# A change to a kernel

A Trainium2 kernel in raw Bass. Each change is traced through the code before it is run; then its result is given, and at the end why.

## The inputs

From the reference program:

~~~python
kernel_name = 'mk_adj_resnorm_d2_adj_r2_87d675'
~~~

The reference program's inputs, by name, type and shape:

~~~text
x: float32 [8, 1024, 128]
adj: int32 [1024, 1024]
L0_gnn_Wq: float32 [128, 128]
L0_gnn_bq: float32 [128]
L0_gnn_Wk: float32 [128, 128]
L0_gnn_bk: float32 [128]
L0_gnn_Wv: float32 [128, 128]
L0_gnn_bv: float32 [128]
L0_gnn_Wo: float32 [128, 128]
L0_gnn_bo: float32 [128]
L0_gnn_gamma: float32 [128]
L0_gnn_beta: float32 [128]
L1_gnn_W: float32 [128, 128]
L1_gnn_a: float32 [256, 1]
~~~

## The kernel

This version passes the check below.

~~~python
import math
from contextlib import ExitStack
import numpy as np
import concourse.bass as bass
from concourse import mybir
F32 = mybir.dt.float32
F32R = mybir.dt.float32r
BF16 = mybir.dt.bfloat16
U8 = mybir.dt.uint8
I32 = mybir.dt.int32
ALU = mybir.AluOpType
ACT = mybir.ActivationFunctionType
AX = mybir.AxisListType
P = 128
HEADS = 4
SCORE_CLIP = 10.0
NEG_SLOPE = 0.2
LN_EPS = 1e-5
TINY = 1e-30
NEG_BIG = -1e30
def build(nc, x, adj, Wq, bq, Wk, bk, Wv, bv, Wo, bo, gamma, beta, W1, a1, out):
    B, N, F = x.shape
    assert F == P and N % P == 0
    NT = N // P
    DH = F // HEADS
    HALF = 512
    NH = N // HALF
    Q = 4
    NQ = N // Q
    assert NT * Q == DH and NT == 8
    SCALE = 1.0 / math.sqrt(DH)
    LO = float(np.exp(np.float32(-SCORE_CLIP)))
    HI = float(np.exp(np.float32(SCORE_CLIP)))
    E_SLOTS = 3
    LAG = 2
    P_SLOTS = 2 * HEADS
    SEL_ROWS = NT * Q * P // N
    EARLY = 4
    STACKS = 8 * HEADS
    CUT = 6
    GROUPS = ((0, 1), (2, 3), (4, 5), (6, 7))
    with ExitStack() as ctx:
        def sb(name, shape, dt=F32):
            return ctx.enter_context(nc.sbuf_tensor(name, shape, dt))
        def sem(name):
            return ctx.enter_context(nc.semaphore(name))
        ident = sb("ident", [P, P])
        ident_bf = sb("ident_bf", [P, P], BF16)
        ones32 = sb("ones32", [P, DH])
        one_hot = sb("one_hot", [P, 2 * DH - 1])
        sel = sb("sel", [P, NT * Q, P], F32R)
        quad_first = sb("quad_first", [P, 1])
        w1_nat = sb("w1_nat", [P, F])
        w_t = sb("w_t", [P, 5, F])
        bias_col = sb("bias_col", [P, 3])
        rows = sb("rows", [P, 3, F])
        a_sb = sb("a_sb", [P, 2])
        wa = sb("wa", [P, 2])
        eps_col = sb("eps_col", [P, 1])
        lo_col = sb("lo_col", [P, 1])
        clip_t = sb("clip_t", [P, NT, N])
        keep_t = sb("keep_t", [P, NT, N], U8)
        bias_n = sb("bias_n", [P, NT, N], BF16)
        x_sb = sb("x_sb", [P, NT, F])
        xT = sb("xT", [P, N])
        k_st = sb("k_st", [P, HEADS, N], F32R)
        q_st = sb("q_st", [P, HEADS, N], F32R)
        v_sb = sb("v_sb", [P, NT, F])
        e_sb = sb("e_sb", [P, E_SLOTS, N])
        p_sb = sb("p_sb", [P, P_SLOTS, N])
        u_sb = sb("u_sb", [P, NT, N])
        r_sb = sb("r_sb", [P, NQ])
        r_part = sb("r_part", [P, 2, 2, NQ], F32R)
        x1 = sb("x1", [P, NT, F])
        stats = sb("stats", [P, NT, 6])
        halves = sb("halves", [P, 4, NT])
        mean = sb("mean", [P, NT])
        f_var = sb("f_var", [P, NT])
        ln_var = sb("ln_var", [P, NT])
        rstd_col = sb("rstd_col", [P, NT])
        sd_col = sb("sd_col", [P, NT, 2])
        row_max = sb("row_max", [P, NT])
        m_col = sb("m_col", [P, NT])
        u_cols = sb("u_cols", [P, 2, NT])
        d_slope = sb("d_slope", [P, NT])
        m_tmp = sb("m_tmp", [P, NT])
        den = sb("den", [P, NT])
        shift_col = m_tmp
        q_hi = u_sb[:, 0, :].bitcast(F32R)
        q_lo = u_sb[:, 1, :].bitcast(F32R)
        k_hi = u_sb[:, 2, :].bitcast(F32R)
        k_lo = u_sb[:, 3, :].bitcast(F32R)
        adj_i = [(u_sb if t < 4 else p_sb)[:, 4 + t % 4, :].bitcast(I32) for t in range(NT)]
        adj_bf = [[p_sb[:, 2 * n + m, 0:N // 2].bitcast(BF16) for m in range(2)] for n in range(2)]
        sel_flat = clip_t[:, 0:SEL_ROWS, :]
        w_nat = [xT[:, n * F:(n + 1) * F] for n in range(4)] + [w1_nat[:]]
        x1T = u_sb[:, 4, :]
        wh = u_sb[:, 5, :]
        parts = [p_sb[:, n, :] for n in range(len(GROUPS))]
        xb = p_sb[:, 4, :]
        x_beta = p_sb[:, 5, :]
        y0 = p_sb[:, 6, :]
        g0 = p_sb[:, 7, :]
        z0 = p_sb[:, 0, :]
        hT = u_sb[:, 4, :]
        h_exp = u_sb[:, 5, :]
        h1 = u_sb[:, 6, :]
        den_sb = u_sb[:, 7, :]
        z1 = u_sb[:, 7, :]
        out_sb = u_sb[:, 7, :]
        ps = [ctx.enter_context(nc.psum_tensor(f"ps{n}", [P, N], F32)) for n in range(2)]
        ps_u = ctx.enter_context(nc.psum_tensor("ps_u", [P, N], F32))
        ps_rest = ctx.enter_context(nc.psum_tensor("ps_rest", [P, N], F32))
        ps_sum = ps_rest[:, 0:HALF]
        ps_small = ps_rest[:, HALF:N]
        def adj_t(m, t):
            return ps[m][:, t % 2 * HALF:(t % 2 + 1) * HALF].bitcast(BF16)
        chunk_sums = (ps_sum[:, 0:NQ], ps_small[:, 0:NQ])
        w_loaded = sem("w_loaded")
        b_loaded = sem("b_loaded")
        adj_loaded = [sem(f"adj_loaded{t}") for t in range(NT)]
        ident_ready = sem("ident_ready")
        memsets = sem("memsets")
        consts = sem("consts")
        sel_ready = sem("sel_ready")
        adj_cmp = sem("adj_cmp")
        adj_ps = sem("adj_ps")
        adj_used = sem("adj_used")
        wT_ps = sem("wT_ps")
        wT_ready = sem("wT_ready")
        wa_ps = sem("wa_ps")
        wa_ready = sem("wa_ready")
        bo_ready = sem("bo_ready")
        x_loaded = sem("x_loaded")
        xT_ps = sem("xT_ps")
        xT_ready = sem("xT_ready")
        q_ps = sem("q_ps")
        k_ps = sem("k_ps")
        v_ps = sem("v_ps")
        hi_ready = sem("hi_ready")
        lo_ready = sem("lo_ready")
        v_ready = sem("v_ready")
        stacked = sem("stacked")
        scores_ready = sem("scores_ready")
        exp_ready = sem("exp_ready")
        probs_ready = sem("probs_ready")
        u_ready = sem("u_ready")
        u_saved = sem("u_saved")
        sums_done = sem("sums_done")
        r_chain = sem("r_chain")
        r_split = sem("r_split")
        r_ps = sem("r_ps")
        u_scaled = sem("u_scaled")
        added = sem("added")
        o_ps = sem("o_ps")
        xb_ready = sem("xb_ready")
        var_ready = sem("var_ready")
        rstd_ready = sem("rstd_ready")
        act_chain = sem("act_chain")
        dve_chain = sem("dve_chain")
        shift_ready = sem("shift_ready")
        x1_ready = sem("x1_ready")
        x1_more = sem("x1_more")
        x1T_ps = sem("x1T_ps")
        x1T_ready = sem("x1T_ready")
        wh_ps = sem("wh_ps")
        drow_ps = sem("drow_ps")
        sd_ps = sem("sd_ps")
        wh_ready = sem("wh_ready")
        m_ready = sem("m_ready")
        mrow_ps = sem("mrow_ps")
        slope_ready = sem("slope_ready")
        shifted = sem("shifted")
        exp1_ready = sem("exp1_ready")
        probs1_ready = sem("probs1_ready")
        h_ps = sem("h_ps")
        hT_ready = sem("hT_ready")
        den_ready = sem("den_ready")
        den_ps = sem("den_ps")
        hp_ps = sem("hp_ps")
        den_inv = sem("den_inv")
        h1_ready = sem("h1_ready")
        elu_exp = sem("elu_exp")
        out_ready = sem("out_ready")
        out_stored = sem("out_stored")
        ADDS = sum(len(g) - 1 for g in GROUPS) + 1
        DVE_CHAIN = 22
        ACT_CHAIN = 4
        def adds_before(j):
            return sum(1 for g in GROUPS for c in g[1:] if c < j)
        TAIL_PE = {4: "turn", 6: "den"}
        TAIL_ACT = {3: "save", 7: "divide", 9: "elu", 19: "rstd"}
        TAIL_DVE = {3: "den", 7: "inverse", 9: "residual", 11: "elu", 13: "stats0", 15: "stats1",
                    17: "variance", 21: "out0", 23: "out1"}
        MAX_TILES = (range(0, 6), range(6, NT))
        block = ctx.enter_context(nc.Block())
        @block.sync
        def _(sp):
            sp.dma_start(x_sb[:], x[0].rearrange("(t p) f -> p t f", p=P)).then_inc(x_loaded, 16)
            for n, w in enumerate((Wq, Wk, Wv, Wo, W1)):
                sp.dma_start(w_nat[n], w).then_inc(w_loaded, 16)
            for t in range(NT // 2):
                sp.dma_start(adj_i[t], adj[t * P:(t + 1) * P, :]).then_inc(adj_loaded[t], 16)
            def stack(i):
                for n, (hi, lo, st, low) in enumerate(((q_hi, q_lo, q_st, (0, 1, 0, 1)),
                                                       (k_hi, k_lo, k_st, (0, 0, 1, 1)))):
                    for part, src, done in ((0, hi, hi_ready), (1, lo, lo_ready)):
                        sp.wait_ge(done, i * 2 + n + 1)
                        for quad in range(4):
                            if low[quad] == part:
                                for h in range(HEADS):
                                    sp.dma_start(st[quad * DH:(quad + 1) * DH, h, :].bitcast(F32),
                                                 src[h * DH:(h + 1) * DH, :].bitcast(F32)
                                                 ).then_inc(stacked, 16)
            def batch(i, last):
                if not last:
                    sp.wait_ge(xb_ready, i * 2 + 2)
                    sp.dma_start(x_sb[:], x[bass.ds(i + 1, 1)].rearrange("a (t p) f -> p (a t) f", p=P)
                                 ).then_inc(x_loaded, 16)
                    stack(i + 1)
                sp.wait_ge(out_ready, i + 1)
                sp.dma_start(out[bass.ds(i, 1)].rearrange("a (t p) f -> p (a t) f", p=P),
                             out_sb.rearrange("p (t f) -> p t f", f=F)).then_inc(out_stored, 16)
            stack(0)
            with sp.Fori(0, B - 1) as i:
                batch(i, False)
            batch(B - 1, True)
            sp.wait_ge(out_stored, 16 * B + 16)
        @block.gpsimd
        def _(pool):
            pool.memset(ident[:], 0.0).then_inc(memsets, 1)
            pool.memset(ident_bf[:], 0.0).then_inc(memsets, 1)
            pool.wait_ge(memsets, 2)
            for m in (ident, ident_bf):
                pool.affine_select(out=m[:], in_=m[:], compare_op=ALU.not_equal, fill=1.0, base=0,
                                   pattern=[[-1, P]], channel_multiplier=1).then_inc(ident_ready, 1)
            pool.memset(eps_col[:], LN_EPS).then_inc(consts, 1)
            pool.memset(lo_col[:], LO).then_inc(consts, 1)
            pool.memset(ones32[:], 1.0).then_inc(consts, 1)
            pool.memset(quad_first[:], 0.0).then_inc(memsets, 1)
            pool.memset(one_hot[:], 0.0).then_inc(memsets, 1)
            pool.memset(sel_flat, 0.0).then_inc(memsets, 1)
            pool.wait_ge(memsets, 5)
            pool.memset(one_hot[:, DH - 1:DH], 1.0).then_inc(consts, 1)
            sel_v = sel_flat.rearrange("p a (k h d) -> p (a k) h d", h=HEADS, d=DH)
            pool.affine_select(out=sel_v, in_=sel_v, compare_op=ALU.not_equal, fill=1.0, base=0,
                               pattern=[[-1, NT * Q], [-DH, HEADS], [0, DH]], channel_multiplier=1
                               ).then_inc(consts, 1)
            for h in range(HEADS):
                pool.wait_ge(consts, 5 + h)
                pool.memset(quad_first[h * DH:h * DH + 1, :], 1.0).then_inc(consts, 1)
            pool.wait_ge(bo_ready, 1)
            def batch(i):
                pool.wait_ge(x_loaded, i * 16 + 16)
                pool.wait_ge(u_ready, (i + 1) * NT * NH)
                for dst, row in ((xb, 0), (x_beta, 2)):
                    pool.tensor_tensor(dst.rearrange("p (t f) -> p t f", f=F), x_sb[:],
                                       rows[:, row:row + 1, :].broadcast_to([P, NT, F]), ALU.add
                                       ).then_inc(xb_ready, 1)
            with pool.Fori(0, B) as i:
                batch(i)
        @block.scalar
        def _(act):
            for n, b in enumerate((bq, bk, bv)):
                act.dma_start(bias_col[:, n:n + 1], b.rearrange("(p o) -> p o", o=1)).then_inc(b_loaded, 16)
            for n, b in enumerate((bo, gamma, beta)):
                act.dma_start(rows[:, n, :], b.rearrange("(o f) -> o f", o=1).broadcast_to([P, F])
                              ).then_inc(b_loaded, 16)
            act.dma_start(a_sb[:, 0:1], a1[0:P, :]).then_inc(b_loaded, 16)
            act.dma_start(a_sb[:, 1:2], a1[P:2 * P, :]).then_inc(out_stored, 16)
            for t in range(NT // 2, NT):
                act.dma_start(adj_i[t], adj[t * P:(t + 1) * P, :]).then_inc(adj_loaded[t], 16)
            act.preload_act_table_set("natural_log_exp_and_others")
            act.wait_ge(wT_ps, 1)
            act.activation(w_t[:, 0:4, :].rearrange("p a f -> p (a f)"), ps_u[:, 0:4 * F], ACT.Copy
                           ).then_inc(wT_ready, 1)
            act.activation(w_t[:, 4, :], ps_u[:, 4 * F:5 * F], ACT.Copy).then_inc(wT_ready, 1)
            def rstd_of(i, k, step):
                act.wait_ge(var_ready, i * 3 + k + 1)
                act.activation(ln_var[:], f_var[:], ACT.Ln, bias=eps_col[:], scale=1.0 / F
                               ).then_inc(act_chain, 1)
                act.wait_ge(act_chain, i * ACT_CHAIN + step)
                act.activation(rstd_col[:], ln_var[:], ACT.Exp, scale=-0.5).then_inc(rstd_ready, 1)
            def save_xT(i):
                act.wait_ge(xT_ps, i + 1)
                act.activation(xT[:], ps[0][:], ACT.Copy).then_inc(xT_ready, 1)
            def high_parts(i):
                act.wait_ge(q_ps, i + 1)
                act.activation(q_hi, ps[1][:], ACT.Identity, bias=bias_col[:, 0:1]).then_inc(hi_ready, 1)
                act.wait_ge(k_ps, i + 1)
                act.activation(k_hi, ps[0][:], ACT.Identity, bias=bias_col[:, 1:2]).then_inc(hi_ready, 1)
            def save_v(i):
                act.wait_ge(v_ps, i + 1)
                act.activation(v_sb[:].rearrange("p t f -> p (t f)"), ps_u[:], ACT.Copy
                               ).then_inc(v_ready, 1)
            def first_layer(i, tail):
                def save_u(j, half):
                    act.wait_ge(u_ready, i * NT * NH + j * NH + half + 1)
                    if half == 0:
                        if j == 0:
                            act.wait_ge(stacked, i * STACKS * 16 + STACKS * 16)
                        elif j == 5 and tail:
                            act.wait_ge(out_ready, i)
                        elif j == NT - 1:
                            act.wait_ge(out_stored, i * 16 + 16)
                    act.activation(u_sb[:, j, half * HALF:(half + 1) * HALF],
                                   ps_u[:, half * HALF:(half + 1) * HALF], ACT.Copy).then_inc(u_saved, 1)
                for g in range(NT * HEADS):
                    act.wait_ge(scores_ready, i * NT * HEADS + g + 1)
                    if g >= E_SLOTS:
                        act.wait_ge(probs_ready, i * NT * HEADS + g - E_SLOTS + 1)
                    elif tail:
                        act.wait_ge(probs1_ready, i * NT - (NT - 1 - g) % E_SLOTS)
                    act.activation(e_sb[:, g % E_SLOTS, :], ps[g % 2][:], ACT.Exp, scale=SCALE
                                   ).then_inc(exp_ready, 1)
                    if tail and g in TAIL_ACT:
                        second_end(i - 1, TAIL_ACT[g])
                    j, half = divmod(g - 2 * HEADS - LAG + 1, HEADS)
                    if j >= 0 and half < NH:
                        save_u(j, half)
                saved = max(0, NT * HEADS - 2 * HEADS - LAG + 1)
                for j in range(NT):
                    for half in range(NH):
                        if j * HEADS + half >= saved:
                            save_u(j, half)
            def layers(i, last):
                if not last:
                    save_xT(i + 1)
                rstd_of(i, 0, 1)
                if not last:
                    high_parts(i + 1)
                    save_v(i + 1)
                rstd_of(i, 1, 2)
                act.wait_ge(shift_ready, i + 1)
                for t in range(NT // 2, NT):
                    ins = act.activation(x1[:, t, :], z0[:, t * P:(t + 1) * P], ACT.Identity,
                                         bias=shift_col[:, t:t + 1], scale=rstd_col[:, t:t + 1])
                ins.then_inc(x1_more, 1)
                for half in range(NH):
                    s = slice(half * HALF, (half + 1) * HALF)
                    act.wait_ge(x1T_ps, i * 2 + half + 1)
                    act.activation(x1T[:, s], ps_u[:, s], ACT.Copy).then_inc(x1T_ready, 1)
                act.wait_ge(wh_ps, i + 1)
                act.activation(wh, ps[1][:], ACT.Copy).then_inc(wh_ready, 1)
                def exp1(t):
                    act.wait_ge(shifted, i * NT + t + 1)
                    act.activation(e_sb[:, t % E_SLOTS, :], e_sb[:, t % E_SLOTS, :], ACT.Exp
                                   ).then_inc(exp1_ready, 1)
                for t in range(NT):
                    if t >= E_SLOTS:
                        act.wait_ge(probs1_ready, i * NT + t - E_SLOTS + 1)
                    for n, which in enumerate(((0, HALF), (HALF, N)) if t == 0 else ((0, N),)):
                        s = slice(*which)
                        if t == 0:
                            act.wait_ge(mrow_ps, i * 3 + n + 1)
                        ins = act.activation(e_sb[:, t % E_SLOTS, s], ps[0][:, s], ACT.Identity,
                                             bias=d_slope[:, t:t + 1])
                    ins.then_inc(slope_ready, 1)
                    if t:
                        exp1(t - 1)
                exp1(NT - 1)
            def second_end(i, step):
                if step == "save":
                    act.wait_ge(h_ps, i * 2 + 2)
                    act.activation(hT, ps_u[:], ACT.Copy).then_inc(hT_ready, 1)
                elif step == "divide":
                    act.wait_ge(hp_ps, i + 1)
                    act.wait_ge(den_inv, i + 1)
                    for t in range(NT):
                        ins = act.activation(h1[:, t * P:(t + 1) * P], ps_u[:, t * P:(t + 1) * P],
                                             ACT.Identity, scale=den[:, t:t + 1])
                    ins.then_inc(h1_ready, 1)
                elif step == "elu":
                    act.wait_ge(h1_ready, i + 1)
                    act.activation(h_exp, h1, ACT.Relu, scale=-1.0).then_inc(act_chain, 1)
                    act.wait_ge(act_chain, i * ACT_CHAIN + 3)
                    act.activation(h_exp, h_exp, ACT.Exp, scale=-1.0).then_inc(elu_exp, 1)
                elif step == "rstd":
                    rstd_of(i, 2, 4)
            save_xT(0)
            act.wait_ge(b_loaded, 7 * 16)
            high_parts(0)
            save_v(0)
            act.wait_ge(consts, 5 + HEADS)
            act.activation(sel[:].rearrange("p k m -> p (k m)"),
                           sel_flat.rearrange("p a c -> p (a c)"), ACT.Copy).then_inc(sel_ready, 1)
            act.wait_ge(sel_ready, 1)
            for t in range(NT):
                q = slice(t * P, (t + 1) * P)
                for m, dst, bias, scale in ((0, clip_t, lo_col[:], HI), (1, keep_t, 0.0, 255.0)):
                    act.wait_ge(adj_ps, 2 * t + m + 1)
                    act.activation(dst[:, :, q], adj_t(m, t).rearrange("p (c q) -> p c q", q=P),
                                   ACT.Identity, bias=bias, scale=scale).then_inc(adj_used, 1)
            first_layer(0, False)
            with act.Fori(0, B - 1) as i:
                layers(i, False)
                first_layer(i + 1, True)
            layers(B - 1, True)
            for step in TAIL_ACT.values():
                second_end(B - 1, step)
        @block.tensor
        def _(pe):
            pe.wait_ge(ident_ready, 2)
            pe.wait_ge(w_loaded, 5 * 16)
            for n in range(5):
                mm = pe.transpose(ps_u[:, n * F:(n + 1) * F], w_nat[n], ident[:])
            mm.then_inc(wT_ps, 1)
            def queries_keys(i):
                pe.wait_ge(x_loaded, i * 16 + 16)
                for t in range(NT):
                    mm = pe.transpose(ps[0][:, t * P:(t + 1) * P], x_sb[:, t, :], ident[:])
                mm.then_inc(xT_ps, 1)
                if isinstance(i, int) and i == 0:
                    pe.wait_ge(wT_ready, 2)
                pe.wait_ge(xT_ready, i + 1)
                for n, (dst, done) in enumerate(((ps[1], q_ps), (ps[0], k_ps))):
                    for half in range(NH):
                        s = slice(half * HALF, (half + 1) * HALF)
                        mm = pe.matmul(dst[:, s], w_t[:, n, :], xT[:, s], start=True, stop=True)
                    mm.then_inc(done, 1)
            def values(i):
                for t in range(NT):
                    mm = pe.matmul(ps_u[:, t * P:(t + 1) * P], xT[:, t * P:(t + 1) * P], w_t[:, 2, :],
                                   start=True, stop=True)
                mm.then_inc(v_ps, 1)
            def scores(i, j, h, tail):
                g = j * HEADS + h
                if g == 0:
                    if tail:
                        pe.wait_ge(slope_ready, i * NT)
                    else:
                        pe.wait_ge(lo_ready, i * 2 + 2)
                    pe.wait_ge(stacked, i * STACKS * 16 + STACKS * 16)
                elif g == 1:
                    if tail:
                        pe.wait_ge(shifted, i * NT)
                else:
                    pe.wait_ge(exp_ready, i * NT * HEADS + g - 1)
                for half in range(NH):
                    s = slice(half * HALF, (half + 1) * HALF)
                    mm = pe.matmul(ps[g % 2][:, s], k_st[:, h, j * P:(j + 1) * P], q_st[:, h, s],
                                   start=True, stop=True)
                mm.then_inc(scores_ready, 1)
            def first_layer(i, tail):
                def probs(j, h):
                    return p_sb[:, (j * HEADS + h) % P_SLOTS, :]
                def times_v(j, half):
                    if j:
                        pe.wait_ge(u_saved, i * NT * NH + (j - 1) * NH + half + 1)
                    elif half == 0:
                        pe.wait_ge(v_ready, i + 1)
                        if tail:
                            pe.wait_ge(h1_ready, i)
                    s = slice(half * HALF, (half + 1) * HALF)
                    for h in range(HEADS):
                        d = slice(h * DH, (h + 1) * DH)
                        mm = pe.matmul(ps_u[d, s], v_sb[:, j, d], probs(j, h)[:, s], start=True, stop=True)
                    mm.then_inc(u_ready, 1)
                def sums(j, quarters):
                    if quarters[0] == 0:
                        pe.wait_ge(probs_ready, i * NT * HEADS + (j + 1) * HEADS)
                    for c in quarters:
                        k = j * Q + c
                        for h in range(HEADS):
                            mm = pe.matmul(chunk_sums[j >= CUT][h * DH:(h + 1) * DH, :],
                                           one_hot[:, DH - 1 - k:2 * DH - 1 - k],
                                           probs(j, h)[:, c * NQ:(c + 1) * NQ],
                                           start=(k in (0, CUT * Q)), stop=(k in (CUT * Q - 1, NT * Q - 1)),
                                           skip_group_check=True)
                    if k in (CUT * Q - 1, NT * Q - 1):
                        mm.then_inc(sums_done, 1)
                for g in range(EARLY if tail else 0, NT * HEADS + HEADS + LAG, 2):
                    if g < NT * HEADS:
                        for n in (g, g + 1):
                            scores(i, n // HEADS, n % HEADS, tail)
                    if tail and g in TAIL_PE:
                        second_end(i - 1, TAIL_PE[g])
                    for n in (g, g + 1):
                        j, piece = divmod(n - HEADS - LAG, HEADS)
                        if j == NT - 1 and piece % 2 == 0:
                            if piece == 0:
                                pe.wait_ge(r_split, i * 2 + 1)
                                pe.wait_ge(exp_ready, (i + 1) * NT * HEADS)
                                for k in range(3):
                                    inverse_sums(i, k)
                            else:
                                inverse_sums(i, 3)
                        if j >= 0 and piece < 2:
                            sums(j, (2 * piece, 2 * piece + 1))
                        elif j >= 0:
                            times_v(j, piece - 2)
            def inverse_sums(i, j):
                if j == 0:
                    pe.wait_ge(sel_ready, 1)
                if j == CUT:
                    pe.wait_ge(r_split, i * 2 + 2)
                if j >= 2:
                    pe.wait_ge(u_scaled, i * NT + j - 1)
                for c in range(Q):
                    for n in range(2):
                        mm = pe.matmul(ps[j % 2][:, c * NQ:(c + 1) * NQ], sel[:, j * Q + c, :],
                                       r_part[:, int(j >= CUT), n, :], start=(n == 0), stop=(n == 1))
                mm.then_inc(r_ps, 1)
            def layers(i, last):
                def project(n, half):
                    j = GROUPS[n][-1]
                    final = n == len(GROUPS) - 1
                    if half == 0 and n == 0:
                        pe.wait_ge(u_saved, (i + 1) * NT * NH)
                    if half == 0 or final:
                        pe.wait_ge(added, i * ADDS + adds_before(j + 1) + (half if final else 0))
                    for t in range(half * NT // 2, (half + 1) * NT // 2):
                        mm = pe.matmul(ps_u[:, t * P:(t + 1) * P], parts[n][:, t * P:(t + 1) * P],
                                       w_t[:, 3, :], start=(n == 0 and t == half * NT // 2),
                                       stop=final, skip_group_check=True)
                    if final:
                        mm.then_inc(o_ps, 1)
                for j in range(4, NT):
                    inverse_sums(i, j)
                    for n, half in ((n, half) for n in range(len(GROUPS) - 1) for half in range(2)):
                        if j == min(GROUPS[n][-1] + 3 + half, NT - 1):
                            project(n, half)
                project(len(GROUPS) - 1, 0)
                project(len(GROUPS) - 1, 1)
                if not last:
                    queries_keys(i + 1)
                    pe.wait_ge(var_ready, i * 3 + 1)
                    values(i + 1)
                if not last:
                    pe.wait_ge(v_ready, i + 2)
                for half in range(NH):
                    pe.wait_ge((x1_ready, x1_more)[half], i + 1)
                    for t in range(half * NT // 2, (half + 1) * NT // 2):
                        mm = pe.transpose(ps_u[:, t * P:(t + 1) * P], x1[:, t, :], ident[:])
                    mm.then_inc(x1T_ps, 1)
                pe.wait_ge(wa_ready, 1)
                for half in range(NH):
                    pe.wait_ge(x1T_ready, i * 2 + half + 1)
                    s = slice(half * HALF, (half + 1) * HALF)
                    mm = pe.matmul(ps_rest[:, s], wa[:, 1:2].broadcast_to([P, P]), x1T[:, s],
                                   start=True, stop=True)
                mm.then_inc(drow_ps, 1)
                if not last:
                    pe.wait_ge(lo_ready, i * 2 + 4)
                for t in range(NT):
                    mm = pe.matmul(ps[0][:, 2 * t:2 * t + 2], x1T[:, t * P:(t + 1) * P], wa[:],
                                   start=True, stop=True)
                mm.then_inc(sd_ps, 1)
                for t in range(NT):
                    mm = pe.matmul(ps[1][:, t * P:(t + 1) * P], x1T[:, t * P:(t + 1) * P], w1_nat[:],
                                   start=True, stop=True)
                mm.then_inc(wh_ps, 1)
                pe.wait_ge(wh_ready, i + 1)
                for half in range(NH):
                    pe.wait_ge(m_ready, i * 2 + half + 1)
                    for n, dst in ((1, ps[0]), (0, ps[1])):
                        for t in MAX_TILES[half]:
                            mm = pe.transpose(dst[:, t * P:(t + 1) * P],
                                              u_cols[:, n, t:t + 1].broadcast_to([P, P]), ident[:])
                        if half or n:
                            mm.then_inc(mrow_ps, 1)
                def sums1(group):
                    for half in range(NH):
                        s = slice(half * HALF, (half + 1) * HALF)
                        for c in range(4):
                            mm = pe.matmul((ps_sum, ps_small)[half][c * DH:(c + 1) * DH, :], ones32[:],
                                           p_sb[:, 4 * group + c, s], start=(group == 0),
                                           stop=(group == 1), skip_group_check=True)
                    mm.then_inc(h_ps, 1)
                for t in range(NT):
                    if t in (NT - 3, NT - 2) and not last:
                        scores(i + 1, 0, t - NT + 3, True)
                    pe.wait_ge(probs1_ready, i * NT + t + 1)
                    for half in range(NH):
                        s = slice(half * HALF, (half + 1) * HALF)
                        pe.matmul(ps_u[:, s], wh[:, t * P:(t + 1) * P], p_sb[:, t, s],
                                  start=(t == 0), stop=(t == NT - 1), skip_group_check=True)
                    if t == 3:
                        sums1(0)
                if not last:
                    for g in range(2, EARLY):
                        scores(i + 1, 0, g, True)
                sums1(1)
            def second_end(i, step):
                if step == "den":
                    pe.wait_ge(den_ready, i * 2 + 2)
                    for t in range(NT):
                        mm = pe.matmul(ps_small[:, t:t + 1], den_sb[:, t * P:(t + 1) * P], quad_first[:],
                                       start=True, stop=True)
                    mm.then_inc(den_ps, 1)
                elif step == "turn":
                    pe.wait_ge(hT_ready, i + 1)
                    for t in range(NT):
                        mm = pe.transpose(ps_u[:, t * P:(t + 1) * P], hT[:, t * P:(t + 1) * P], ident[:])
                    mm.then_inc(hp_ps, 1)
            queries_keys(0)
            values(0)
            pe.wait_ge(b_loaded, 7 * 16)
            pe.wait_ge(out_stored, 16)
            pe.matmul(ps_small[:, 0:2], w_t[:, 4, :], a_sb[:], start=True, stop=True)
            pe.matmul(ps_small[:, P:2 * P], bias_col[:, 2:3].broadcast_to([P, P]), w_t[:, 3, :],
                      start=True, stop=True).then_inc(wa_ps, 1)
            pe.wait_ge(lo_ready, 2)
            for t in range(NT):
                pe.wait_ge(adj_cmp, 3 * t + 2)
                if t >= 2:
                    pe.wait_ge(adj_used, 2 * (t - 1))
                for m in range(2):
                    for c in range(NT):
                        mm = pe.transpose(adj_t(m, t)[:, c * P:(c + 1) * P],
                                          adj_bf[t % 2][m][:, c * P:(c + 1) * P], ident_bf[:])
                    mm.then_inc(adj_ps, 1)
            pe.wait_ge(consts, 5 + HEADS)
            pe.wait_ge(adj_used, 2 * NT)
            first_layer(0, False)
            with pe.Fori(0, B - 1) as i:
                layers(i, False)
                first_layer(i + 1, True)
            layers(B - 1, True)
            for step in TAIL_PE.values():
                second_end(B - 1, step)
        @block.vector
        def _(dve):
            def low_parts(i):
                for n, (src, hi, lo) in enumerate(((ps[1], q_hi, q_lo), (ps[0], k_hi, k_lo))):
                    dve.wait_ge(hi_ready, i * 2 + n + 1)
                    dve.scalar_tensor_tensor(out=lo, in0=src[:], scalar=bias_col[:, n:n + 1],
                                             in1=hi.bitcast(F32), op0=ALU.add, op1=ALU.subtract
                                             ).then_inc(lo_ready, 1)
            def tiles(ap):
                return ap.rearrange("p (t f) -> p t f", f=F)
            HALF_TILES = (range(0, NT // 2), range(NT // 2, NT))
            def invert(i, part):
                steps = [i * 6 + part * 3]
                def chain(ins):
                    steps[0] = steps[0] + 1
                    ins.then_inc(r_chain, 1)
                    dve.wait_ge(r_chain, steps[0])
                dve.wait_ge(sums_done, i * 2 + part + 1)
                chain(dve.tensor_scalar(r_sb[:], chunk_sums[part], TINY, None, ALU.max))
                chain(dve.reciprocal(r_sb[:], r_sb[:]))
                chain(dve.tensor_copy(r_part[:, part, 0, :], r_sb[:]))
                dve.tensor_tensor(r_part[:, part, 1, :], r_sb[:], r_part[:, part, 0, :].bitcast(F32),
                                  ALU.subtract).then_inc(r_split, 1)
            def first_layer(i, end):
                for g in range(NT * HEADS):
                    j = g // HEADS
                    if g == (CUT + 1) * HEADS:
                        invert(i, 0)
                    if g % HEADS == 0:
                        if j >= 2:
                            dve.wait_ge(u_ready, i * NT * NH + (j - 1) * NH)
                        elif end:
                            dve.wait_ge(h_ps, i * 2 - 1 + j)
                    dve.wait_ge(exp_ready, i * NT * HEADS + g + 1)
                    dve.scalar_tensor_tensor(out=p_sb[:, g % P_SLOTS, :], in0=e_sb[:, g % E_SLOTS, :],
                                             scalar=LO, in1=clip_t[:, j, :], op0=ALU.max,
                                             op1=ALU.min).then_inc(probs_ready, 1)
                    if end and g in TAIL_DVE:
                        end(TAIL_DVE[g])
            def layers(i, last):
                steps = [0]
                def mark(ins):
                    steps[0] += 1
                    ins.then_inc(dve_chain, 1)
                    return steps[0]
                def need(step):
                    dve.wait_ge(dve_chain, i * DVE_CHAIN + step)
                def chain(ins):
                    need(mark(ins))
                def take_stats(src, which):
                    for t in which:
                        ins = dve.bn_stats(stats[:, t, :], src[:, t, :])
                    return ins
                def variance():
                    dve.tensor_tensor(halves[:, 0, :], stats[:, :, 1], stats[:, :, 4], ALU.add)
                    step = mark(dve.tensor_tensor(halves[:, 1, :], stats[:, :, 1], stats[:, :, 4],
                                                  ALU.subtract))
                    dve.tensor_tensor(halves[:, 2, :], stats[:, :, 2], stats[:, :, 5], ALU.add)
                    need(step)
                    dve.tensor_tensor(halves[:, 3, :], halves[:, 1, :], halves[:, 1, :], ALU.mult)
                    chain(dve.tensor_scalar(mean[:], halves[:, 0, :], 0.5, None, ALU.mult))
                    dve.scalar_tensor_tensor(out=f_var[:], in0=halves[:, 3, :], scalar=F / 4,
                                             in1=halves[:, 2, :], op0=ALU.mult, op1=ALU.add
                                             ).then_inc(var_ready, 1)
                def normalise(src, dst, which):
                    for t in which:
                        ins = dve.tensor_scalar(dst[:, t, :], src[:, t, :], mean[:, t:t + 1],
                                                rstd_col[:, t:t + 1], ALU.subtract, ALU.mult)
                    return ins
                starts = {g[0]: n for n, g in enumerate(GROUPS)}
                group_of = {j: n for n, g in enumerate(GROUPS) for j in g}
                def add(j):
                    n = group_of[j]
                    dve.wait_ge(u_scaled, i * NT + j + 1)
                    if j - 1 not in starts:
                        dve.wait_ge(added, i * ADDS + adds_before(j))
                    for s in (slice(0, N),) if j < NT - 1 else (slice(0, HALF), slice(HALF, N)):
                        dve.tensor_tensor(parts[n][:, s], parts[n][:, s], u_sb[:, j, s], ALU.add
                                          ).then_inc(added, 1)
                for j in range(NT):
                    if j == 3:
                        invert(i, 1)
                    dve.wait_ge(u_saved, i * NT * NH + (j + 1) * NH)
                    dve.wait_ge(r_ps, i * NT + j + 1)
                    dst = parts[starts[j]] if j in starts else u_sb[:, j, :]
                    dve.tensor_tensor(dst, u_sb[:, j, :], ps[j % 2][:], ALU.mult).then_inc(u_scaled, 1)
                    if j and j - 1 not in starts:
                        add(j - 1)
                add(NT - 1)
                dve.wait_ge(xb_ready, i * 2 + 2)
                for half in range(NH):
                    s = slice(half * HALF, (half + 1) * HALF)
                    dve.wait_ge(o_ps, i * 2 + half + 1)
                    step = mark(dve.tensor_tensor(y0[:, s], ps_u[:, s], xb[:, s], ALU.add))
                    if half:
                        take_stats(tiles(y0), HALF_TILES[0])
                    else:
                        first = step
                        need(first)
                need(step)
                chain(take_stats(tiles(y0), HALF_TILES[1]))
                variance()
                for t in range(NT):
                    ins = dve.scalar_tensor_tensor(out=tiles(g0)[:, t, :], in0=tiles(y0)[:, t, :],
                                                   scalar=mean[:, t:t + 1], in1=rows[:, 1, :],
                                                   op0=ALU.subtract, op1=ALU.mult)
                chain(ins)
                dve.wait_ge(rstd_ready, i * 3 + 1)
                done = []
                for which in HALF_TILES:
                    for t in which:
                        ins = dve.scalar_tensor_tensor(out=tiles(z0)[:, t, :], in0=tiles(g0)[:, t, :],
                                                       scalar=rstd_col[:, t:t + 1],
                                                       in1=tiles(x_beta)[:, t, :],
                                                       op0=ALU.mult, op1=ALU.add)
                    done.append(mark(ins))
                need(done[0])
                take_stats(tiles(z0), HALF_TILES[0])
                need(done[1])
                chain(take_stats(tiles(z0), HALF_TILES[1]))
                variance()
                dve.wait_ge(rstd_ready, i * 3 + 2)
                dve.scalar_tensor_tensor(out=shift_col[:], in0=mean[:], scalar=-1.0, in1=rstd_col[:],
                                         op0=ALU.mult, op1=ALU.mult).then_inc(shift_ready, 1)
                normalise(tiles(z0), x1, HALF_TILES[0]).then_inc(x1_ready, 1)
                if not last:
                    low_parts(i + 1)
                dve.wait_ge(drow_ps, i + 1)
                dve.memset(m_col[:], 0.0)
                for half, which in enumerate(MAX_TILES):
                    w = slice(which[0], which[-1] + 1)
                    for t in which:
                        ins = dve.tensor_tensor_reduce(p_sb[:, t, :], ps_rest[:], bias_n[:, t, :], 1.0,
                                                       NEG_BIG, ALU.add, ALU.max, row_max[:, t:t + 1])
                    if half == 0:
                        dve.wait_ge(sd_ps, i + 1)
                        ins = dve.tensor_copy(sd_col[:].rearrange("p t c -> p (t c)"), ps[0][:, 0:2 * NT])
                    chain(ins)
                    step = mark(dve.tensor_tensor(m_tmp[:, w], row_max[:, w], sd_col[:, w, 0], ALU.add))
                    dve.tensor_scalar(d_slope[:, w], sd_col[:, w, 1], NEG_SLOPE, None, ALU.mult)
                    need(step)
                    chain(dve.scalar_tensor_tensor(out=m_col[:, w], in0=m_tmp[:, w], scalar=NEG_SLOPE,
                                                   in1=m_tmp[:, w], op0=ALU.mult, op1=ALU.max))
                    dve.tensor_tensor(u_cols[:, 0, w], sd_col[:, w, 0], m_col[:, w], ALU.subtract)
                    dve.scalar_tensor_tensor(out=u_cols[:, 1, w], in0=sd_col[:, w, 0], scalar=NEG_SLOPE,
                                             in1=m_col[:, w], op0=ALU.mult, op1=ALU.subtract
                                             ).then_inc(m_ready, 1)
                dve.wait_ge(mrow_ps, i * 3 + 3)
                def mask1(t):
                    dve.wait_ge(exp1_ready, i * NT + t + 1)
                    dve.tensor_tensor(p_sb[:, t, :], e_sb[:, t % E_SLOTS, :], keep_t[:, t, :], ALU.min
                                      ).then_inc(probs1_ready, 1)
                for t in range(NT):
                    dve.wait_ge(slope_ready, i * NT + t + 1)
                    dve.scalar_tensor_tensor(out=e_sb[:, t % E_SLOTS, :], in0=ps[1][:],
                                             scalar=sd_col[:, t, 1:2], in1=e_sb[:, t % E_SLOTS, :],
                                             op0=ALU.add, op1=ALU.max).then_inc(shifted, 1)
                    if t:
                        mask1(t - 1)
                mask1(NT - 1)
                left = {}
                def end(step):
                    if step == "den":
                        dve.wait_ge(h_ps, i * 2 + 2)
                        dve.tensor_copy(den_sb[:, 0:HALF], ps_sum).then_inc(den_ready, 1)
                        dve.tensor_copy(den_sb[:, HALF:N], ps_small).then_inc(den_ready, 1)
                    elif step == "inverse":
                        dve.wait_ge(den_ps, i + 1)
                        dve.reciprocal(den[:], ps_small[:, 0:NT]).then_inc(den_inv, 1)
                    elif step == "residual":
                        dve.wait_ge(h1_ready, i + 1)
                        left["z1"] = mark(dve.scalar_tensor_tensor(
                            out=tiles(z1), in0=tiles(h1), scalar=0.0, in1=x1[:], op0=ALU.max,
                            op1=ALU.add))
                    elif step == "elu":
                        need(left["z1"])
                        dve.wait_ge(elu_exp, i + 1)
                        left["h1"] = mark(dve.scalar_tensor_tensor(
                            out=h1, in0=h_exp, scalar=-1.0, in1=z1, op0=ALU.add, op1=ALU.add))
                    elif step == "stats0":
                        need(left["h1"])
                        take_stats(tiles(h1), HALF_TILES[0])
                    elif step == "stats1":
                        left["stats"] = mark(take_stats(tiles(h1), HALF_TILES[1]))
                    elif step == "variance":
                        need(left["stats"])
                        variance()
                    elif step == "out0":
                        dve.wait_ge(rstd_ready, i * 3 + 3)
                        normalise(tiles(h1), tiles(out_sb), HALF_TILES[0])
                    elif step == "out1":
                        normalise(tiles(h1), tiles(out_sb), HALF_TILES[1]).then_inc(out_ready, 1)
                        assert steps[0] == DVE_CHAIN, steps
                return end
            dve.wait_ge(b_loaded, 7 * 16)
            low_parts(0)
            for t in range(NT):
                dve.wait_ge(adj_loaded[t], 16)
                if t >= 2:
                    dve.wait_ge(adj_ps, 2 * (t - 1))
                nonzero, positive = adj_bf[t % 2]
                dve.tensor_scalar(nonzero, adj_i[t], 0.0, None, ALU.not_equal).then_inc(adj_cmp, 1)
                dve.tensor_scalar(positive, adj_i[t], 0.0, None, ALU.is_gt).then_inc(adj_cmp, 1)
                dve.wait_ge(adj_cmp, 3 * t + 2)
                dve.tensor_scalar(bias_n[:, t, :], positive, -1.0, -NEG_BIG, ALU.add, ALU.mult
                                  ).then_inc(adj_cmp, 1)
            dve.wait_ge(adj_cmp, 3 * NT)
            dve.wait_ge(wa_ps, 1)
            dve.tensor_copy(wa[:], ps_small[:, 0:2]).then_inc(wa_ready, 1)
            dve.scalar_tensor_tensor(out=rows[:, 0, :], in0=ps_small[:, P:2 * P], scalar=float(NT),
                                     in1=rows[:, 0, :], op0=ALU.mult, op1=ALU.add).then_inc(bo_ready, 1)
            first_layer(0, None)
            with dve.Fori(0, B - 1) as i:
                first_layer(i + 1, layers(i, False))
            end = layers(B - 1, True)
            for step in TAIL_DVE.values():
                end(step)
_INS = ["x", "adj", "L0_gnn_Wq", "L0_gnn_bq", "L0_gnn_Wk", "L0_gnn_bk", "L0_gnn_Wv", "L0_gnn_bv",
        "L0_gnn_Wo", "L0_gnn_bo", "L0_gnn_gamma", "L0_gnn_beta", "L1_gnn_W", "L1_gnn_a"]
def kernel(**inputs):
    import numpy as _np
    import concourse.bacc as _bacc
    from concourse import mybir as _mybir
    from concourse.bass_utils import run_bass_kernel_spmd as _run
    nc = _bacc.Bacc("TRN2", target_bir_lowering=False, num_devices=1)
    arrays, args = {}, []
    for name in _INS:
        a = _np.ascontiguousarray(inputs[name])
        arrays[f"in_{name}"] = a
        args.append(nc.dram_tensor(f"in_{name}", a.shape, _mybir.dt.from_np(a.dtype),
                                   kind="ExternalInput").ap())
    shape = tuple(inputs["x"].shape)
    args.append(nc.dram_tensor("out_dram", shape, _mybir.dt.from_np(_np.dtype("float32")),
                               kind="ExternalOutput").ap())
    build(nc, *args)
    r = _run(nc, [arrays], core_ids=[0])
    return r.results[0]["out_dram"]
~~~

## The check

Each version is built for the chip and then run in the instruction-level simulator with its race detector on. The run must end, and the outputs must be finite and agree with the reference within bounds. A version can fail by a data race, a semaphore race, a deadlock, NaN or inf, wrong values, a read of memory that it has not written, or a refusal by the build. The simulator fills memory that was never written with NaN and refuses most reads of bytes that still belong to an earlier tile.

## Change 1, to the kernel above

~~~diff
--- before.py
+++ after.py
@@ -190,8 +190,10 @@
             return sum(1 for g in GROUPS for c in g[1:] if c < j)
         TAIL_PE = {4: "turn", 6: "den"}
         TAIL_ACT = {3: "save", 7: "divide", 9: "elu", 19: "rstd"}
-        TAIL_DVE = {3: "den", 7: "inverse", 9: "residual", 11: "elu", 13: "stats0", 15: "stats1",
+        TAIL_DVE = {3: "den", 6: "inverse", 9: "residual", 11: "elu", 13: "stats0", 15: "stats1",
                     17: "variance", 21: "out0", 23: "out1"}
+        HELD = {6: (6,), 8: (7, 8, 9)}
+        DVE_KEEPS = (0, 2, 4, 6)
         MAX_TILES = (range(0, 6), range(6, NT))
         block = ctx.enter_context(nc.Block())
         @block.sync
@@ -199,7 +201,9 @@
             sp.dma_start(x_sb[:], x[0].rearrange("(t p) f -> p t f", p=P)).then_inc(x_loaded, 16)
             for n, w in enumerate((Wq, Wk, Wv, Wo, W1)):
                 sp.dma_start(w_nat[n], w).then_inc(w_loaded, 16)
-            for t in range(NT // 2):
+            sp.dma_start(a_sb[:, 0:1], a1[0:P, :]).then_inc(b_loaded, 16)
+            sp.dma_start(a_sb[:, 1:2], a1[P:2 * P, :]).then_inc(out_stored, 16)
+            for t in range(NT):
                 sp.dma_start(adj_i[t], adj[t * P:(t + 1) * P, :]).then_inc(adj_loaded[t], 16)
             def stack(i):
                 for n, (hi, lo, st, low) in enumerate(((q_hi, q_lo, q_st, (0, 1, 0, 1)),
@@ -266,10 +270,6 @@
             for n, b in enumerate((bo, gamma, beta)):
                 act.dma_start(rows[:, n, :], b.rearrange("(o f) -> o f", o=1).broadcast_to([P, F])
                               ).then_inc(b_loaded, 16)
-            act.dma_start(a_sb[:, 0:1], a1[0:P, :]).then_inc(b_loaded, 16)
-            act.dma_start(a_sb[:, 1:2], a1[P:2 * P, :]).then_inc(out_stored, 16)
-            for t in range(NT // 2, NT):
-                act.dma_start(adj_i[t], adj[t * P:(t + 1) * P, :]).then_inc(adj_loaded[t], 16)
             act.preload_act_table_set("natural_log_exp_and_others")
             act.wait_ge(wT_ps, 1)
             act.activation(w_t[:, 0:4, :].rearrange("p a f -> p (a f)"), ps_u[:, 0:4 * F], ACT.Copy
@@ -378,16 +378,18 @@
                 elif step == "rstd":
                     rstd_of(i, 2, 4)
             save_xT(0)
+            act.wait_ge(consts, 5 + HEADS)
+            act.activation(sel[:].rearrange("p k m -> p (k m)"),
+                           sel_flat.rearrange("p a c -> p (a c)"), ACT.Copy).then_inc(sel_ready, 1)
             act.wait_ge(b_loaded, 7 * 16)
             high_parts(0)
             save_v(0)
-            act.wait_ge(consts, 5 + HEADS)
-            act.activation(sel[:].rearrange("p k m -> p (k m)"),
-                           sel_flat.rearrange("p a c -> p (a c)"), ACT.Copy).then_inc(sel_ready, 1)
             act.wait_ge(sel_ready, 1)
             for t in range(NT):
                 q = slice(t * P, (t + 1) * P)
                 for m, dst, bias, scale in ((0, clip_t, lo_col[:], HI), (1, keep_t, 0.0, 255.0)):
+                    if m and t in DVE_KEEPS:
+                        continue
                     act.wait_ge(adj_ps, 2 * t + m + 1)
                     act.activation(dst[:, :, q], adj_t(m, t).rearrange("p (c q) -> p c q", q=P),
                                    ACT.Identity, bias=bias, scale=scale).then_inc(adj_used, 1)
@@ -475,7 +477,7 @@
                             scores(i, n // HEADS, n % HEADS, tail)
                     if tail and g in TAIL_PE:
                         second_end(i - 1, TAIL_PE[g])
-                    for n in (g, g + 1):
+                    for n in (HELD.get(g) if tail and g in HELD else (g, g + 1)):
                         j, piece = divmod(n - HEADS - LAG, HEADS)
                         if j == NT - 1 and piece % 2 == 0:
                             if piece == 0:
@@ -568,7 +570,7 @@
                                            stop=(group == 1), skip_group_check=True)
                     mm.then_inc(h_ps, 1)
                 for t in range(NT):
-                    if t in (NT - 3, NT - 2) and not last:
+                    if t >= NT - 3 and not last:
                         scores(i + 1, 0, t - NT + 3, True)
                     pe.wait_ge(probs1_ready, i * NT + t + 1)
                     for half in range(NH):
@@ -578,7 +580,7 @@
                     if t == 3:
                         sums1(0)
                 if not last:
-                    for g in range(2, EARLY):
+                    for g in range(3, EARLY):
                         scores(i + 1, 0, g, True)
                 sums1(1)
             def second_end(i, step):
@@ -825,6 +827,11 @@
                 dve.wait_ge(adj_cmp, 3 * t + 2)
                 dve.tensor_scalar(bias_n[:, t, :], positive, -1.0, -NEG_BIG, ALU.add, ALU.mult
                                   ).then_inc(adj_cmp, 1)
+                if t - 1 in DVE_KEEPS:
+                    dve.wait_ge(adj_ps, 2 * t)
+                    dve.tensor_scalar(keep_t[:, :, (t - 1) * P:t * P],
+                                      adj_t(1, t - 1).rearrange("p (c q) -> p c q", q=P), 255.0, None,
+                                      ALU.mult).then_inc(adj_used, 1)
             dve.wait_ge(adj_cmp, 3 * NT)
             dve.wait_ge(wa_ps, 1)
             dve.tensor_copy(wa[:], ps_small[:, 0:2]).then_inc(wa_ready, 1)
~~~

### Trace

1. Hunks in order.
 - `TAIL_DVE` runs "inverse" after g=6. `HELD` and `DVE_KEEPS` are new.
 - sync: both `a_sb` loads and all eight adj loads move here (`b_loaded`, `out_stored`, `adj_loaded`). scalar loses them.
 - scalar: the `sel` copy moves ahead of the `b_loaded` wait (`consts`, `sel_ready`, `clip_t`).
 - scalar: the m=1 pass is skipped for t in 0, 2, 4, 6 (`adj_ps`, `adj_used`, `keep_t`, `ps[1]`).
 - tensor: `HELD` moves piece 7 from g=6 to g=8 (`ps_sum`, `p_sb`).
 - tensor: score g=2 moves into the t=7 trip of `layers`.
 - vector: `keep_t` for even tiles is written here, with `.then_inc(adj_used, 1)`.

2. Moved DMAs. `b_loaded` still gets six increments of 16 from scalar and one from sync, and its waits are for `7 * 16`, the full total. `out_stored` gets 16 from the `a_sb[:, 1:2]` load. The first output store comes only after `out_ready`, which depends on PE having passed `pe.wait_ge(out_stored, 16)`. So nothing else can meet that wait. Each adj tile keeps its own semaphore and destination. Closed.

3. `sel` copy. Can it stall or read early? `consts` reaches 9 from gpsimd alone: eps, lo, ones32, one_hot, the select, then four quad writes. None waits on scalar. `clip_t[:, 0:4, :]` is overwritten only after `act.wait_ge(sel_ready, 1)`. PE needs `xT_ready` first, and `save_xT(0)` still precedes the copy. Closed.

4. The new vector instruction as an operand. `adj_t(1, t - 1)` is [P, 512] fp32 viewed as 1024 bf16, one bank. The Trainium skill says VectorE may read PSUM at any dtype aligned to its element, and the output is U8 in SBUF. For even tiles it reads the first bank of `ps[1]`. The odd-tile transposes write the second bank. The operand is legal, and `dve.wait_ge(adj_ps, 2 * t)` covers tile t-1 being produced.

5. Does the vector wait form a cycle? At t=1 it needs `adj_ps` 2, from PE tile 0, which needs `adj_cmp` 2. At t=3 it needs 6, so PE tile 2, which needs `adj_cmp` 8 (positive of tile 2, already issued) and `adj_used` 2. At t=7 it needs 14, so PE tile 6, which needs `adj_cmp` 20 and `adj_used` 10. Vector has done keep0, keep2, keep4 by then, and scalar can supply the remainder. No cycle.

6. What does PE's wait on `adj_used` now prove? The lines are `pe.wait_ge(adj_cmp, 3 * t + 2)` and `pe.wait_ge(adj_used, 2 * (t - 1))`. Tile t overwrites the banks of tile t-2. Previously scalar alone incremented `adj_used`, in order, so 2(t-1) named exactly tiles 0..t-2. Now scalar gives clip0, clip1, keep1, clip2, clip3, keep3, ..., and vector gives keep0, keep2, keep4, keep6.

7. Even trip, t=2. Value 2 could come from clip0 and clip1, or from clip0 and keep0. `adj_cmp` 8 comes from the positive pass of tile 2, which vector issues after keep0. The Trainium skill calls VectorE's queue strict FIFO, and a held or drained successor starts later, so keep0 is finished. keep2 cannot have run, since PE tile 2 has not. Hence value 2 does contain clip0 as well. Data for t=2 is protected through the other semaphore, although the count alone has several possible contributors.

8. Odd trip, t=3. PE needs `adj_cmp` 11 and `adj_used` 4. The intended four are clip0, keep0, clip1, keep1. Can keep2 arrive among them? Vector at t=3 issues nonzero (10), positive (11) and bias (12), then waits for `adj_ps` 6. PE reached 6 by finishing tile 2, before it stands at the t=3 wait. So vector may run keep2 and increment while PE is waiting.

9. Is keep1 ordered before keep2? keep1 runs on scalar after `adj_ps` 4. PE tile 2 waited only for `adj_used` 2, which requires clip0. Inside the adjacency loop vector's path to keep2 waits on `adj_loaded`, `adj_ps` and `adj_cmp`, none incremented by scalar. So keep1 and keep2 are unordered.
 clip0 + keep0 + clip1 + keep2 makes 4 with keep1 still reading.

10. What follows? PE tile 3, m=1, writes `adj_t(1, 3)`, the second bank of `ps[1]`. keep1 reads `adj_t(1, 1)`, the same bank. No other wait stands between them: `adj_cmp` is vector-only. This would be a write under a read and a PSUM bank conflict. Its origin is the wait at 4, which two unrelated increments can meet.

11. Later odd trips. At t=5 PE waits for 8: keep0, keep2 and possibly keep4 from vector leave five needed of scalar's six through tile 3, so keep3 may be missing. At t=7 the wait for 12 can count keep6 in place of keep5. The final `pe.wait_ge(adj_used, 2 * NT)` is the full total of 12 + 4 = 16, so it is sound.

12. `HELD`. In the tail, g=6 does piece 6 only, and g=8 does 7, 8, 9. Piece 7 is `times`-free: `divmod(1, 4)` gives j=0, piece=1, so `sums(0, (2, 3))`, still after piece 6 and before `times_v`. No piece is lost. Order of matmuls into `ps_sum` is unchanged.

13. "inverse" at g=6. It waits for `den_ps`, from PE's den step at g=6, which follows scores 6 and 7. Score 7 needs the exp of g=5 complete, which needs the mask of g=2 only. Den needs `den_ready`, issued by vector at g=3. Scalar's divide at g=7 then gets `den_inv`. No cycle. It reads `ps_small` while pieces 6 and 7 write `ps_sum`, another bank.

14. Score g=2 at t=7. It waits for the exp of g=0, which needs score 0 (issued at t=5) and `probs1_ready` at seven of this pass, that is mask 6. None depends on PE's t=7 matmul. `ps[0]` is overwritten only after that exp has read it. Closed.

15. Weighing. Every other hunk closes. The shared `adj_used` does not: at t=3, 5 and 7 increments from two engines with no order between them can satisfy PE's partial count. This holds by structure on every schedule, even where scalar happens to be early. The bank race in `ps[1]` is its consequence and needs the unlucky timing or a detector that reaches the write. The wait is met first, so a semaphore race on `adj_used` is forecast, with a data race as the next likeliest report.

Verdict before the run: it fails with a semaphore race (chance of passing: 6 in 100).

### Result

The version failed with a semaphore race.

~~~text
SemaphoreRace: DVE (I-2324) increments semaphore 116:adj_used from 5 to 6 and is not ordered after PE (I-942)'s wait for it >= 4, which can be met by Activation (I-253) (incremented it to 3), Activation (I-255) (incremented it to 4) and also by Activation (I-253) (incremented it to 3) and this update: on hardware the wait may pass after either.
~~~

## Trying a fix

Steps 8 and 9 found it: PE (I-942)'s wait for `adj_used` >= 4 is the t=3 wait, Activation I-253 and I-255 raise it to 3 and 4, and DVE I-2324, likely keep2, raises 5 to 6. A repair needs one counter per reading engine.

~~~diff
--- before.py
+++ after.py
@@ -127,4 +127,5 @@
         adj_ps = sem("adj_ps")
         adj_used = sem("adj_used")
+        adj_kept = sem("adj_kept")
         wT_ps = sem("wT_ps")
         wT_ready = sem("wT_ready")
@@ -607,5 +608,7 @@
                 pe.wait_ge(adj_cmp, 3 * t + 2)
                 if t >= 2:
-                    pe.wait_ge(adj_used, 2 * (t - 1))
+                    kept = sum(1 for n in DVE_KEEPS if n < t - 1)
+                    pe.wait_ge(adj_used, 2 * (t - 1) - kept)
+                    pe.wait_ge(adj_kept, kept)
                 for m in range(2):
                     for c in range(NT):
@@ -614,5 +617,6 @@
                     mm.then_inc(adj_ps, 1)
             pe.wait_ge(consts, 5 + HEADS)
-            pe.wait_ge(adj_used, 2 * NT)
+            pe.wait_ge(adj_used, 2 * NT - len(DVE_KEEPS))
+            pe.wait_ge(adj_kept, len(DVE_KEEPS))
             first_layer(0, False)
             with pe.Fori(0, B - 1) as i:
@@ -832,5 +836,5 @@
                     dve.tensor_scalar(keep_t[:, :, (t - 1) * P:t * P],
                                       adj_t(1, t - 1).rearrange("p (c q) -> p c q", q=P), 255.0, None,
-                                      ALU.mult).then_inc(adj_used, 1)
+                                      ALU.mult).then_inc(adj_kept, 1)
             dve.wait_ge(adj_cmp, 3 * NT)
             dve.wait_ge(wa_ps, 1)
~~~

Each counter now has one engine raising it in program order, so a later increment always follows those counted. At t=3 PE asks for clip0, clip1, keep1 (3) and keep0 (1); at t=5 and t=7 for 6 and 2, 9 and 3; at the end 12 and 4. The waits ask only for work that earlier PE tiles release, so no cycle appears. The remaining risk is a second fault in the moved score or `HELD` pieces. Chance of passing: 88 in 100.

The patched version passed the check.

The run confirms that `adj_used` and `adj_kept`, each raised by one engine, satisfy the check, with every other hunk of change 1 left in place; the patched version was not run on a chip. The patch cures the fault. One counter per engine is one repair and not the only one: a wait that orders tile 2's keep on vector after tile 1's keep on scalar would also meet the rule at tile 3. At each trip PE still waits for the reads of tiles 0 to t-2, so no overlap that was safe is given up. The printed code shows no other partial wait on the split count. The moved DMAs, `sel`, `HELD` and the earlier score were not tested alone.

## Why change 1 failed

The rule that decides, where every increment is 1 as here: a wait for at least a count is safe from an increment that it did not count only if that increment is ordered after the wait, or after the increments that the wait counted. The message applies it to `adj_used`, and tile 2's keep on vector is ordered after neither. It is the only vector increment that fits the message: tile 0's keep comes before the `adj_cmp` count that PE waits for at tile 2, and the keeps of tiles 4 and 6 need PE tiles that come after the wait. In the first kernel scalar alone incremented `adj_used`, in order, so every later increment followed those counted.

A chip could be harmed: PE may transpose into the second bank of `ps[1]` while scalar still reads it, and the Trainium skill's PSUM page gives that as a collision with wrong reads. On a chip: not run.

The trace in hindsight. Steps 8 and 9 decided it. Step 1 overstates one move: sync already loaded adjacency tiles 0 to 3, and only tiles 4 to 7 came over from scalar. Recounting step 11 gives 3 + 5 = 8 at tile 5, and 9 scalar plus 3 vector increments at tile 7, with keep 6 able to replace keep 5; it holds. The consequence in step 10, a write into the bank that keep 1 reads, was not reported by the failing run; the patched version removes it, because tile 3 now waits for scalar's count of 3, which includes keep 1. The passing run also settles, for the simulator and for the version as a whole, the doubts about the moved DMAs, `sel`, `HELD`, "inverse" and the earlier score, which it retains.

To carry over. When part of one engine's work moves to a second engine that increments the same semaphore, list for each partial-count wait every increment that could arrive before it passes. Where an increment that the wait does not count is ordered neither after the wait nor after the increments that it counts, add that order or give each producer its own count.
